# Per-step job placement in the batch pipeline: one slot generator shared by the PE, ACT and DVE streams, with a revised ACT order

A Trainium2 kernel in raw Bass, reviewed for correctness before it was run.

## The reference

~~~python
import numpy as np
import jax
import jax.numpy as jnp
def _softmax(x, axis=-1):
    return jax.nn.softmax(x, axis=axis)
def _gelu(x):
    return jax.nn.gelu(x, approximate=True)
def _silu(x):
    return jax.nn.silu(x)
def _sigmoid(x):
    return jax.nn.sigmoid(x)
def _layernorm(x, axis=-1, eps=1e-05):
    m = jnp.mean(x, axis=axis, keepdims=True)
    v = jnp.var(x, axis=axis, keepdims=True)
    return (x - m) / jnp.sqrt(v + eps)
def _scatter_add(tgt, idx, src, axis=0):
    return tgt.at[idx].add(src)
def _segment_sum(src, seg, n):
    return jax.ops.segment_sum(src, seg, n)
kernel_name = 'mk_decoder_postln_d1_seqx_r4_5c9d6a'
def setup_inputs(seed: int=0):
    np.random.seed(seed)
    _w = jnp.asarray
    def _rec_inputs():
        import jax
        import jax.numpy as jnp
        _rk = jax.random.key(seed)
        x = -0.0002928 + 1 * jax.random.normal(jax.random.fold_in(_rk, 1), (16, 256, 256), jnp.float32)
        _lenS = 256 - jax.random.randint(jax.random.fold_in(_rk, 7), (16,), 0, max(1, 256 // 4) + 1, jnp.int32)
        _lenS2 = 77 - jax.random.randint(jax.random.fold_in(_rk, 8), (16,), 0, max(1, 77 // 4) + 1, jnp.int32)
        _ctx_1024P = jax.random.normal(jax.random.fold_in(_rk, 11), (16, 16, 256), jnp.float32)
        _ctx_1024c = jax.random.dirichlet(jax.random.fold_in(_rk, 511), 0.3 * jnp.ones((16,), jnp.float32), (16, 77))
        _ctx_1024t = jnp.einsum('bsk,bkd->bsd', _ctx_1024c, _ctx_1024P)
        _ctx_1024t = _ctx_1024t * jax.lax.rsqrt(jnp.mean(jnp.square(_ctx_1024t)) + 1e-12) * 0.953939
        ctx_1024 = -1.39393e-06 + 0.999914 * (_ctx_1024t + 0.3 * jax.random.normal(jax.random.fold_in(_rk, 611), (16, 77, 256), jnp.float32))
        return (x, ctx_1024)
    x, ctx_1024 = _rec_inputs()
    def _L0_attn_setup():
        import jax, jax.numpy as jnp
        import numpy as np
        import math
        NUM_HEADS = 16
        SEGMENT_SIZE = 128
        DILATION = 2
        def hilbert_map(seq_len: int) -> np.ndarray:
            if seq_len <= 64:
                return np.arange(seq_len, dtype=np.int64)
            g = int(math.ceil(math.sqrt(seq_len)))
            fm = np.zeros(seq_len, dtype=np.int64)
            idx = 0
            for row in range(g):
                cols = range(g) if row % 2 == 0 else range(g - 1, -1, -1)
                for col in cols:
                    lp = row * g + col
                    if lp < seq_len and idx < seq_len:
                        fm[lp] = idx
                        idx += 1
            return fm
        key = jax.random.key(seed)
        k1, k2, k3 = jax.random.split(key, 3)
        B, S, D = (2, 2048, 256)
        x = jax.random.normal(k1, (B, S, D), dtype=jnp.float32)
        W_qkv = jax.random.normal(k2, (D, 3 * D), dtype=jnp.float32) * 0.02
        W_out = jax.random.normal(k3, (D, D), dtype=jnp.float32) * 0.02
        return {'x': x, 'W_qkv': W_qkv, 'W_out': W_out}
    _L0_attn_all = _L0_attn_setup()
    _L0_attn_in = {k: v for k, v in _L0_attn_all.items() if k in ('W_qkv', 'W_out')}
    del _L0_attn_all
    def _L0_xattn_setup():
        import jax, jax.numpy as jnp
        import numpy as np
        H = 16
        D_MODEL = 256
        D_K = D_MODEL // H
        key = jax.random.key(seed)
        ks = jax.random.split(key, 11)
        B, S = (2, 512)
        scale = 1.0 / np.sqrt(D_MODEL)
        inp = {'query': jax.random.normal(ks[0], (B, S, D_MODEL), dtype=jnp.float32), 'key': jax.random.normal(ks[1], (B, S, D_MODEL), dtype=jnp.float32), 'value': jax.random.normal(ks[2], (B, S, D_MODEL), dtype=jnp.float32), 'Wq': jax.random.normal(ks[3], (D_MODEL, D_MODEL), dtype=jnp.float32) * scale, 'bq': jnp.zeros((D_MODEL,), dtype=jnp.float32), 'Wk': jax.random.normal(ks[4], (D_MODEL, D_MODEL), dtype=jnp.float32) * scale, 'bk': jnp.zeros((D_MODEL,), dtype=jnp.float32), 'Wv': jax.random.normal(ks[5], (D_MODEL, D_MODEL), dtype=jnp.float32) * scale, 'bv': jnp.zeros((D_MODEL,), dtype=jnp.float32), 'Wo': jax.random.normal(ks[6], (D_MODEL, D_MODEL), dtype=jnp.float32) * scale, 'bo': jnp.zeros((D_MODEL,), dtype=jnp.float32)}
        return inp
    _L0_xattn_all = _L0_xattn_setup()
    _L0_xattn_in = {k: v for k, v in _L0_xattn_all.items() if k in ('Wq', 'bq', 'Wk', 'bk', 'Wv', 'bv', 'Wo', 'bo')}
    del _L0_xattn_all
    def _L0_ffn_setup():
        import jax, jax.numpy as jnp
        import numpy as np
        B, S, D, E, F = (2, 512, 256, 14, 512)
        key = jax.random.key(seed)
        k = jax.random.split(key, 4)
        h = jax.random.normal(k[0], (B, S, D), dtype=jnp.float32)
        router_w = jax.random.normal(k[1], (D, E), dtype=jnp.float32) * 0.02
        w1 = jax.random.uniform(k[2], (E, D, F), dtype=jnp.float32, minval=-1.0, maxval=1.0) * float(np.sqrt(6.0 / D))
        w2 = jax.random.uniform(k[3], (E, F, D), dtype=jnp.float32, minval=-1.0, maxval=1.0) * float(np.sqrt(6.0 / F))
        b1 = jnp.zeros((E, F), dtype=jnp.float32)
        b2 = jnp.zeros((E, D), dtype=jnp.float32)
        return {'h': h, 'router_w': router_w, 'w1': w1, 'b1': b1, 'w2': w2, 'b2': b2}
    _L0_ffn_all = _L0_ffn_setup()
    _L0_ffn_in = {k: v for k, v in _L0_ffn_all.items() if k in ('router_w', 'w1', 'b1', 'w2', 'b2')}
    del _L0_ffn_all
    return {'x': x, 'ctx_1024': ctx_1024, 'L0_attn_W_qkv': _L0_attn_in['W_qkv'], 'L0_attn_W_out': _L0_attn_in['W_out'], 'L0_xattn_Wq': _L0_xattn_in['Wq'], 'L0_xattn_bq': _L0_xattn_in['bq'], 'L0_xattn_Wk': _L0_xattn_in['Wk'], 'L0_xattn_bk': _L0_xattn_in['bk'], 'L0_xattn_Wv': _L0_xattn_in['Wv'], 'L0_xattn_bv': _L0_xattn_in['bv'], 'L0_xattn_Wo': _L0_xattn_in['Wo'], 'L0_xattn_bo': _L0_xattn_in['bo'], 'L0_ffn_router_w': _L0_ffn_in['router_w'], 'L0_ffn_w1': _L0_ffn_in['w1'], 'L0_ffn_b1': _L0_ffn_in['b1'], 'L0_ffn_w2': _L0_ffn_in['w2'], 'L0_ffn_b2': _L0_ffn_in['b2']}
def reference(x, ctx_1024, L0_attn_W_qkv, L0_attn_W_out, L0_xattn_Wq, L0_xattn_bq, L0_xattn_Wk, L0_xattn_bk, L0_xattn_Wv, L0_xattn_bv, L0_xattn_Wo, L0_xattn_bo, L0_ffn_router_w, L0_ffn_w1, L0_ffn_b1, L0_ffn_w2, L0_ffn_b2):
    import jax
    import jax.numpy as jnp
    def _L0_attn_ref(x, W_qkv, W_out):
        import jax, jax.numpy as jnp
        import numpy as np
        import math
        NUM_HEADS = 16
        SEGMENT_SIZE = 128
        DILATION = 2
        def hilbert_map(seq_len: int) -> np.ndarray:
            if seq_len <= 64:
                return np.arange(seq_len, dtype=np.int64)
            g = int(math.ceil(math.sqrt(seq_len)))
            fm = np.zeros(seq_len, dtype=np.int64)
            idx = 0
            for row in range(g):
                cols = range(g) if row % 2 == 0 else range(g - 1, -1, -1)
                for col in cols:
                    lp = row * g + col
                    if lp < seq_len and idx < seq_len:
                        fm[lp] = idx
                        idx += 1
            return fm
        B, S, Dm = x.shape
        H, Dh = (NUM_HEADS, Dm // NUM_HEADS)
        seg, dil = (SEGMENT_SIZE, DILATION)
        scale = Dh ** (-0.5)
        qkv = (x @ W_qkv).reshape(B, S, 3, H, Dh)
        q = jnp.transpose(qkv[:, :, 0], (0, 2, 1, 3))
        k = jnp.transpose(qkv[:, :, 1], (0, 2, 1, 3))
        v = jnp.transpose(qkv[:, :, 2], (0, 2, 1, 3))
        m = jnp.asarray(hilbert_map(S))
        q, k, v = (q[:, :, m], k[:, :, m], v[:, :, m])
        nseg = S // seg
        qs = q.reshape(B, H, nseg, seg, Dh)
        ks = k.reshape(B, H, nseg, seg, Dh)[:, :, :, ::dil]
        vs = v.reshape(B, H, nseg, seg, Dh)[:, :, :, ::dil]
        scores = jnp.einsum('bhnqd,bhnkd->bhnqk', qs, ks) * scale
        attn = jax.nn.softmax(scores, axis=-1)
        out = jnp.einsum('bhnqk,bhnkd->bhnqd', attn, vs).reshape(B, H, S, Dh)
        inv = jnp.argsort(m)
        out = out[:, :, inv]
        out = jnp.transpose(out, (0, 2, 1, 3)).reshape(B, S, Dm)
        return out @ W_out
    def _L0_xattn_ref(query, key, value, Wq, bq, Wk, bk, Wv, bv, Wo, bo):
        import jax, jax.numpy as jnp
        import numpy as np
        H = 16
        D_MODEL = 256
        D_K = D_MODEL // H
        B, S, _ = query.shape
        def proj(x, W, b):
            y = jnp.einsum('bsd,ed->bse', x, W) + b
            return y.reshape(B, -1, H, D_K).transpose(0, 2, 1, 3)
        q = proj(query, Wq, bq)
        k = proj(key, Wk, bk)
        v = proj(value, Wv, bv)
        scores = jnp.einsum('bhqd,bhkd->bhqk', q, k) / jnp.sqrt(jnp.float32(D_K))
        p = jax.nn.softmax(scores, axis=-1)
        ctx = jnp.einsum('bhqk,bhkd->bhqd', p, v)
        ctx = ctx.transpose(0, 2, 1, 3).reshape(B, S, H * D_K)
        out = jnp.einsum('bsd,ed->bse', ctx, Wo) + bo
        return out
    def _L0_ffn_ref(h, router_w, w1, b1, w2, b2):
        import jax, jax.numpy as jnp
        import numpy as np
        B, S, D, E, F = (2, 512, 256, 14, 512)
        Bb, Ss, Dd = h.shape
        x = h.reshape(-1, Dd)
        logits = x @ router_w
        assignments = jnp.argmax(logits, axis=-1)
        probs = jax.nn.softmax(logits, axis=-1)
        weights = jnp.take_along_axis(probs, assignments[:, None], axis=1)[:, 0]
        hid = jnp.einsum('nd,edf->nef', x, w1) + b1
        hid = jax.nn.gelu(hid, approximate=False)
        all_out = jnp.einsum('nef,efd->ned', hid, w2) + b2
        sel = jnp.take_along_axis(all_out, assignments[:, None, None], axis=1)[:, 0, :]
        moe_out = (sel * weights[:, None]).reshape(Bb, Ss, Dd)
        return moe_out
    x = _layernorm(x + _L0_attn_ref(x, L0_attn_W_qkv, L0_attn_W_out), axis=-1)
    x = _layernorm(x + _L0_xattn_ref(x, ctx_1024, ctx_1024, L0_xattn_Wq, L0_xattn_bq, L0_xattn_Wk, L0_xattn_bk, L0_xattn_Wv, L0_xattn_bv, L0_xattn_Wo, L0_xattn_bo), axis=-1)
    x = _layernorm(x + _L0_ffn_ref(x, L0_ffn_router_w, L0_ffn_w1, L0_ffn_b1, L0_ffn_w2, L0_ffn_b2), axis=-1)
    return x
_drawn_inputs = setup_inputs
def setup_inputs(seed=0):
    import zlib
    import numpy as np
    out = dict(_drawn_inputs(seed))
    spreads = {'L0_xattn_bq': (0.0, 0.1),
     'L0_xattn_bk': (0.0, 0.8),
     'L0_xattn_bv': (0.0, 0.1),
     'L0_xattn_bo': (0.0, 0.1),
     'L0_ffn_b1': (0.0, 0.668),
     'L0_ffn_b2': (0.0, 0.665)}
    factors = {'L0_attn_W_qkv': 2.84, 'L0_attn_W_out': 2.678}
    for name, (base, spread) in spreads.items():
        noise = np.random.default_rng([zlib.crc32(name.encode()), seed]).standard_normal(out[name].shape)
        drawn = base * np.exp(spread * noise) if base else spread * noise
        out[name] = jnp.asarray(drawn.astype(out[name].dtype))
    for name, factor in factors.items():
        out[name] = (out[name] * factor).astype(out[name].dtype)
    return out
~~~

## The kernel before

This version deadlocked:

~~~text
DeadlockException: Deadlock detected!
simulate(): machine quiescent with 5 timeline(s) still parked — deadlock:
  core 0 I-3365: parked on SemWait { wait: SyncWait { sync_type: semaphore, id: 119, ant_name: Some("r_done_a"), wait_mode: sem_ge_imm, wait_value: Some(3), wait_reg: None }, receive_overhead_ns: 4 }
  core 0 I-4819: parked on SemWait { wait: SyncWait { sync_type: semaphore, id: 121, ant_name: Some("pv_done_a"), wait_mode: sem_ge_imm, wait_value: Some(3), wait_reg: None }, receive_overhead_ns: 11 }
  core 0 I-6104: parked on SemWait { wait: SyncWait { sync_type: semaphore, id: 170, ant_name: Some("mean_done1"), wait_mode: sem_ge_imm, wait_value: Some(3), wait_reg: None }, receive_overhead_ns: 8 }
  core 0 I-691: parked on SemWait { wait: SyncWait { sync_type: semaphore, id: 161, ant_name: Some("taken_vx"), wait_mode: sem_ge_imm, wait_value: Some(1), wait_reg: None }, receive_overhead_ns: 12 }
  core 0 I-80: parked on SemWait { wait: SyncWait { sync_type: semaphore, id: 139, ant_name: Some("computed_xT"), wait_mode: sem_ge_imm, wait_value: Some(6), wait_reg: None }, receive_overhead_ns: 0 }
  Core 0: PE waits for DVE, DVE waits for PE.
  The program has branches, so an instruction said to be still to come may never run.
[cut]
~~~

Parts that the change does not touch are left out, as marked.

~~~python
from contextlib import ExitStack
import concourse.bass as bass
import numpy as np
from concourse import mybir
P = 128
F32 = mybir.dt.float32
U32 = mybir.dt.uint32
I32 = mybir.dt.int32
ALU = mybir.AluOpType
ACT = mybir.ActivationFunctionType
AX = mybir.AxisListType.X
EPS = 1e-5
class Signal:
    def __init__(self, sem, per, unit=1):
        self.sem, self.per, self.unit = sem, per, unit
    def at(self, b, k=None):
        k = self.per - 1 if k is None else k
        return (b * self.per + (k + 1)) * self.unit
def wait(eng, sig, b, k=None):
    if isinstance(b, int) and b < 0:
        return
    eng.wait_ge(sig.sem, sig.at(b, k))
def decoder_layer(nc, x, ctx_in, w_qkv, w_out, wq, bq, wk, bk, wv, bv, wo, bo, router_w, w1, b1, w2, b2, out):
    B, S, D = x.shape
    K2 = ctx_in.shape[1]
    E, _, F = w1.shape
    H = 16
    DH = D // H
    SEG = 128
    NSEG = S // SEG
    KEYS = SEG // 2
    KC = D // P
    FC = F // P
    HH = H // KC
    NT = B * S // P
    TPB = S // P
    NTILE = NT + E - 1
    SCALE = float(DH) ** -0.5
    CH = -(-HH * K2 // P)
    LASTROWS = HH * K2 - (CH - 1) * P
# ... lines 41 to 45 left out
    with ExitStack() as top:
        def alloc(stack, name, shape, dt=F32):
            return stack.enter_context(nc.sbuf_tensor(name, shape, dt))
        def psum(name, shape):
            return top.enter_context(nc.psum_tensor(name, shape, F32))
        def signal(name, per, unit=1):
            return Signal(top.enter_context(nc.semaphore(name)), per, unit)
# ... lines 53 to 65 left out
        with ExitStack() as part1:
# ... lines 67 to 89 left out
            den = sb1("den", [P, 2, H])
            rden = sb1("rden", [P, 2, H])
            rden_s = sb1("rden_s", [P, 2, H, DH])
            r_s = sb1("r_s", [P, 2 * P])
# ... lines 94 to 113 left out
            x2T = sb1("x2T", [P, KC, S])
        w_raw = [prob, probT]
        NG = NT * E
        XR = 4
# ... lines 118 to 166 left out
        x2_dram = nc.dram_tensor("x2_rows", (B * S, D), F32, kind="Internal").ap()
# ... lines 168 to 179 left out
        UN = {"a": 2, "x": 4}
# ... lines 181 to 193 left out
        JN = {"xT": 2, "q": 2, "k": 1, "v": 2, "oa": 2, "x1T": 2, "ctxT": 1, "kx": 1, "qx": 2, "vx": 3, "ox": 2,
# ... lines 195 to 210 left out
        dve2 = signal("dve2", 1)
        exp2_done = signal("exp2_done", 1)
        counts_done = signal("counts_done", 1)
        hot_done = signal("hot_done", 1)
        entry_done = signal("entry_done", 1)
        hot_used = signal("hot_used", 1)
        table_done = signal("table_done", 1)
        table_ready = signal("table_ready", 1)
        f_names = ("idx_g_made", "idx_s_made", "xgT_done", "xgT_copied", "h_done", "h_copied", "hT_done", "gelu_done", "y_done",
                   "bias_added", "res_done", "st3_done", "mv3_done", "ve3_done", "rs3_done", "ln3_done")
        f = {n: signal(n, 1) for n in f_names}
        gathered = [signal(f"gathered{m}", 1, 16) for m in range(XR)]
        b2_loaded = [signal(f"b2_loaded{m}", 1, 16) for m in range(XR)]
        stored = [signal(f"stored{m}", 1, 16) for m in range(XR)]
        def wait_ring(eng, ring, g, m, behind=0):
            wait(eng, ring[(m - behind) % XR], g + (m - behind) // XR)
        def exists(b):
            return not isinstance(b, int) or 0 <= b < B
        JOBS = [
            [("ctxT", 0, 2), ("ox", 0, 3), ("x1T", 1, 2), ("kx", 0, 2)],
            [("qx", 0, 2), ("qx", 1, 2), ("x2T", 0, 3)],
            [("vx", 0, 2), ("ox", 1, 3), ("vx", 1, 2), ("vx", 2, 2)],
            [("xT", 0, 0), ("oa", 0, 1), ("xT", 1, 0), ("rt", 0, 3)],
            [("q", 0, 0), ("oa", 1, 1), ("k", 0, 0), ("q", 1, 0)],
            [("v", 0, 0), ("x2T", 1, 3), ("v", 1, 0), ("x1T", 0, 1), ("rt", 1, 3)],
        ]
        PE_ORDER = ("scores", "job", "probT", "job", "attend")
        ACT_ORDER = ("job", "probT", "spread", "rden", "job", "exp")
        DVE_ORDER = ("softmax", "denominator", "layernorm", "normalise")
        LN_STEPS = {4: (1, 0), 5: (1, 1), 1: (2, 0), 3: (2, 1)}
        FLAT = [j for step in JOBS for j in step]
        assert len(FLAT) % 2 == 0
        UNITS = [("a", 0), ("a", 1), ("x", 0), ("x", 1), ("x", 2), ("x", 3)]
        LAG = {"a": 1, "x": 2}
        LAST_LAG = 3
        FIRST_FULL = LAST_LAG + 1
        def job_before(n, i):
            for back in range(2, 4 * len(FLAT), 2):
                m, it = (n - back) % len(FLAT), i + (n - back) // len(FLAT)
                if exists(it - FLAT[m][2]):
                    return FLAT[m][0], FLAT[m][1], it - FLAT[m][2]
            return None
        def unit_at(n, i):
            it = i + n // 6
            kind, k = UNITS[n % 6]
            return kind, k, it - LAG[kind], (n % 6) % 2
        def unit_before(n, i, by):
            for back in range(by, 24, by):
                u = unit_at(n - back, i)
                if exists(u[2]):
                    return u[:3]
            return None
        def wait_for(eng, signals, event):
            if event is not None:
                wait(eng, signals[event[0]], event[2], event[1])
        def bank_of(n):
            return ps_m[:, n % 2, 0:256]
        def jobs_of(step, i):
            start = sum(len(s) for s in JOBS[:step])
            for n, (job, k, lag) in enumerate(JOBS[step], start):
                if exists(i - lag):
                    yield n, job, k, i - lag
        block = top.enter_context(nc.Block())
        DVE_LEXP, DVE_ONEHOT, POOL2 = 3, 7, 4
        out_rows = out.rearrange("b s d -> (b s) d")
        def tail_of_part1(eng):
            for sig in part1_signals:
                wait(eng, sig, B - 1)
        N_LOADS = 12
        def for_tiles(eng, one, extra):
            first, last = 2 * XR, (NTILE - 2) // XR * XR
            for j in range(first):
                one(j, j // XR, j % XR)
            with eng.Fori(first // XR, last // XR) as g:
                for m in range(XR):
                    one(g * XR + m, g, m)
            for j in range(last, NTILE + extra):
                one(j, j // XR, j % XR)
        def loop_batches(eng, iteration):
            for i in range(FIRST_FULL):
                iteration(eng, i)
            with eng.Fori(FIRST_FULL, B) as i:
                iteration(eng, i)
            for i in range(B, B + LAST_LAG):
                iteration(eng, i)
        def settled(eng):
            eng.sem_inc(carried.sem, 1)
        def sp_iteration(sp, i):
            p, a, c, z = i, i - 1, i - 2, i - 3
            if exists(a):
                wait(sp, taken["oa"], a - 1, 1)
                sp.dma_start(xres[:], x_tiles(a)).then_inc(xres_loaded.sem, 16)
                wait(sp, computed["ctxT"], a - 1)
                sp.dma_start(ctx_s[0:K2, :], row_of(ctx_in, a)).then_inc(ctx_loaded.sem, 16)
            if exists(z):
                wait(sp, ln_done[2], z, 0)
                sp.dma_start(x2_tile(z, 0), x2s[:, 0, :]).then_inc(x2_stored[0].sem, 16)
                wait(sp, ln_done[2], z, 1)
                sp.dma_start(x2_tile(z, 1), x2s[:, 1, :]).then_inc(x2_stored[1].sem, 16)
            if not isinstance(i, int) or i < B - 1:
                wait(sp, computed["xT"], p)
                sp.dma_start(xs[:], x_tiles(p + 1)).then_inc(x_loaded.sem, 16)
# ... lines 313 to 323 left out
        def load_experts(sp, e):
            if isinstance(e, int):
                d1, d2, s1, s2 = w1s[:, e], w2s[:, e], w1[e], w2[e]
            else:
                d1 = w1s[:, bass.ds(e, 1)].rearrange("p a c f -> p (a c) f")
                d2 = w2s[:, bass.ds(e, 1)].rearrange("p a c f -> p (a c) f")
# ... lines 330 to 334 left out
        def _(sp):
# ... lines 336 to 338 left out
            load(wqkv_s[:], w_qkv.rearrange("(c p) n -> p c n", p=P))
            for n, w in enumerate((wq, wk, wv, wo)):
                raw = w_raw[n // 2][:, n % 2, 0:KC * D].rearrange("p (c d) -> p c d", c=KC)
                load(raw, w.rearrange("(c p) d -> p c d", p=P))
# ... lines 343 to 360 left out
            def b2_load(j, g, m):
                e = sp.value_load(e_i[0:1, j:j + 1] if isinstance(j, int) else e_i[0:1, bass.ds(j, 1)],
                                  min_val=0, max_val=E - 1)
                wait(sp, f["bias_added"], j - XR)
# ... lines 365 to 369 left out
        def pe_scores(pe, n, i):
            kind, k, b, par = unit_at(n, i)
            if not exists(b):
                return
            wait_for(pe, sub_done, unit_before(n, i, 1))
            if kind == "a":
                wait(pe, taken["q"], b)
                wait(pe, kblk_made, b)
                for h in range(KC):
                    last = nc.tensor.matmul(ps_s[:, h, :], qT[:, h, k * SEG:(k + 1) * SEG],
                                            kblk[:, h, k].rearrange("p h k -> p (h k)"), start=True, stop=True)
            else:
                wait(pe, taken["qx"], b)
                wait(pe, kxblk_made, b)
                t, h = k // 2, k % 2
                for q in range(2):
                    last = nc.tensor.matmul(ps_s[:, q, 0:4 * K2], qxT[:, h, t * P:(t + 1) * P],
                                            kxblk[:, h, 4 * q:4 * q + 4].rearrange("p h k -> p (h k)"),
                                            start=True, stop=True)
            last.then_inc(sc_done[kind].sem, 1)
        def pe_probT(pe, n, i):
            kind, k, b, par = unit_at(n, i)
            if not exists(b):
                return
            wait(pe, exp_done[kind], b, k)
            wait_for(pe, pT_copied, unit_before(n, i, 1))
            width = H * KEYS if kind == "a" else HH * K2
            for c in range(-(-width // P)):
                cols = min(P, width - c * P)
# ... lines 399 to 401 left out
        def pe_attend(pe, n, i):
            kind, k, b, par = unit_at(n, i)
            if not exists(b):
                return
            wait_for(pe, norm_done, unit_before(n, i, 1))
            wait(pe, spread_done[kind], b, k)
            for h in range(KC if kind == "a" else 1):
                last = transpose(ps_r[:, h * P:(h + 1) * P],
                                 rden_s[:, par, h * HH:(h + 1) * HH].rearrange("p h d -> p (h d)"))
            last.then_inc(r_done[kind].sem, 1)
            wait(pe, pT_copied[kind], b, k)
            if kind == "a":
                wait(pe, taken["v"], b)
                for pair in range(H // 2):
                    g, h = pair % 4, pair // 4
                    last = nc.tensor.matmul(ps_o[32 * g:32 * g + 32, h * P:(h + 1) * P],
                                            vA[:, k, 32 * pair:32 * pair + 32],
                                            probT[:, par, pair * P:(pair + 1) * P], start=True, stop=True)
            else:
                wait(pe, taken["vx"], b)
                h = k % 2
                for part in range(2):
                    for g in range(HH // 2):
                        c = 2 * g * K2 // P + part
                        rows = LASTROWS if c == CH - 1 else P
                        off = 32 * (g - G0[c])
                        last = nc.tensor.matmul(ps_o[32 * g:32 * g + 32, 0:P], vX[0:rows, c, h, off:off + 32],
                                                probT[0:rows, par, c * P:(c + 1) * P],
                                                start=(part == 0), stop=(part == 1))
            last.then_inc(pv_done[kind].sem, 1)
        def pe_job(pe, n, job, k, b, i):
            dst = bank_of(n)
            wait_for(pe, taken, job_before(n, i))
# ... lines 435 to 456 left out
            elif job == "q":
                wait(pe, taken["xT"], b)
                last = project(lambda c: wqkv_s[:, c, cols], lambda c: xT[:, c, :])
            elif job == "k":
                for h in range(KC):
                    last = project(lambda c: wqkv_s[:, c, D + h * P:D + (h + 1) * P],
                                   lambda c: xkT[:, c, :, 0, :], dst[:, h * P:], P)
            elif job == "v":
                wait(pe, taken["xT"], b)
                last = project(lambda c: xkT[:, c, k].rearrange("p w k -> p (w k)"),
                               lambda c: wqkv_s[:, c, 2 * D:3 * D])
            elif job == "oa":
                wait(pe, norm_done["a"], b, k)
                last = project(lambda c: oTa[:, c, cols], lambda c: wout_s[:, c, :])
            elif job == "qx":
                wait(pe, taken["x1T"], b)
                last = project(lambda c: wT[:, 0, c, cols], lambda c: x1T[:, c, :])
            elif job == "kx":
                wait(pe, taken["ctxT"], b)
                for h in range(KC):
                    last = project(lambda c: wT[:, 1, c, h * P:(h + 1) * P],
                                   lambda c: ctxT3[:, c].rearrange("p r k -> p (r k)")[:, 0:P], dst[:, h * P:], P)
            elif job == "vx":
                wait(pe, taken["ctxT"], b)
                for m, ch in enumerate(range(2 * k, min(2 * k + 2, CH))):
                    off = ch * P % K2
                    last = project(
                        lambda c: ctxT3[:, c].rearrange("p r k -> p (r k)")[:, off:off + P],
                        lambda c: wT[:, 2, c].rearrange("p (h j) -> p h j", h=KC)[:, :, 32 * G0[ch]:32 * G0[ch] + 64],
                        dst[:, m * P:], P)
            elif job == "ox":
                wait(pe, norm_done["x"], b, 2 * k + 1)
                last = project(lambda c: oTx[:, c, cols], lambda c: wT[:, 3, c, :])
            elif job == "rt":
                wait(pe, taken["x2T"], b, k)
                last = project(lambda c: x2T[:, c, cols], lambda c: router_s[:, c, :], dst, 64)
            last.then_inc(computed[job].sem, 1)
        def pe_iteration(pe, i):
            for s in range(6):
                jobs = list(jobs_of(s, i))
                for what in PE_ORDER:
                    if what == "scores":
                        pe_scores(pe, s, i)
                    elif what == "probT":
                        pe_probT(pe, s - 1, i)
                    elif what == "attend":
                        pe_attend(pe, s - 2, i)
                    elif what == "job" and jobs:
                        pe_job(pe, *jobs.pop(0), i)
                for job in jobs:
                    pe_job(pe, *job, i)
        @block.tensor
        def _(pe):
            pe.wait_ge(w_loaded.sem, 16 * N_LOADS)
            pe.wait_ge(consts_ready.sem, 1)
            for n in range(4):
                raw = w_raw[n // 2][:, n % 2, 0:KC * D].rearrange("p (c d) -> p c d", c=KC)
                ps = (ps_s, ps_t)[n // 2][:, n % 2, :]
                for c in range(KC):
                    for r in range(KC):
                        last = transpose(ps[:, c * D + r * P:c * D + (r + 1) * P], raw[:, r, c * P:(c + 1) * P])
            nc.tensor.transpose(ps_o[:, 0:E * FC], oTa[0:E * FC, 0, 0:P],
                                ident[0:E * FC, 0:E * FC]).then_inc(wT_ready.sem, 1)
            pe.wait_ge(wT_drained.sem, 1)
            for c in range(KC):
                last = nc.tensor.matmul(ps_m[:, 0, 0:D], bv_s[:, c:c + 1].to_broadcast([P, P]), wT[:, 3, c, :],
                                        start=(c == 0), stop=(c == KC - 1))
            last.then_inc(wT_ready.sem, 1)
            pe.wait_ge(bo_ready.sem, 1)
            loop_batches(pe, pe_iteration)
            pe.wait_ge(pool2.sem, POOL2)
            pe.wait_ge(dve2.sem, DVE_ONEHOT)
            hot = onehot[:].rearrange("p t e -> p (t e)")
            nc.tensor.matmul(ps_s[:, 0, 0:NG], tri[:], hot, start=True, stop=True)
            nc.tensor.matmul(ps_s[:, 1, 0:NG], ones[:], hot, start=True, stop=True).then_inc(counts_done.sem, 1)
            pe.wait_ge(entry_done.sem, 1)
            for t in range(NT):
                pe.wait_ge(hot_done.sem, t + 1)
# ... lines 535 to 545 left out
            def expert_of(j):
                return pe.value_load(e_i[0:1, j:j + 1] if isinstance(j, int) else e_i[0:1, bass.ds(j, 1)],
                                     min_val=0, max_val=E - 1)
            def one(j, g, m):
                if not isinstance(j, int) or 1 <= j <= NTILE:
                    wait(pe, f["h_copied"], j - 1)
                    wait(pe, f["gelu_done"], j - 3)
# ... lines 553 to 555 left out
                    last.then_inc(f["hT_done"].sem, 1)
                if not isinstance(j, int) or j < NTILE:
                    e = expert_of(j)
                    wait(pe, f["xgT_copied"], j)
# ... lines 560 to 564 left out
                    last.then_inc(f["h_done"].sem, 1)
                if not isinstance(j, int) or j + 1 < NTILE:
                    gathered_rows(j + 1, g + (m + 1) // XR, (m + 1) % XR)
                if not isinstance(j, int) or 1 <= j <= NTILE:
                    e = expert_of(j - 1)
                    wait(pe, f["gelu_done"], j - 1)
# ... lines 571 to 578 left out
        def act_probT(act, n, i):
            kind, k, b, par = unit_at(n, i)
            if not exists(b):
                return
            wait(act, pT_done[kind], b, k)
            wait_for(act, pv_done, unit_before(n, i, 2))
            if kind == "a":
                last = nc.scalar.copy(probT[:, par, :], ps_t[:].rearrange("p b n -> p (b n)"))
            else:
                nc.scalar.copy(probT[:, par, 0:512], ps_t[:, 0, :])
                last = nc.scalar.copy(probT[0:LASTROWS, par, 512:640], ps_t[0:LASTROWS, 1, 0:P])
            last.then_inc(pT_copied[kind].sem, 1)
        def act_spread(act, n, i):
            kind, k, b, par = unit_at(n, i)
            if not exists(b):
                return
            heads = H if kind == "a" else HH
            wait(act, rec_done[kind], b, k)
            wait_for(act, r_done, unit_before(n, i, 2))
            nc.scalar.copy(rden_s[:, par, 0:heads],
                           rden[:, par, 0:heads, None].to_broadcast([P, heads, DH])).then_inc(
                               spread_done[kind].sem, 1)
        def act_rden(act, n, i):
            kind, k, b, par = unit_at(n, i)
            if not exists(b):
                return
            wait(act, r_done[kind], b, k)
            wait_for(act, norm_done, unit_before(n, i, 1))
            width = KC * P if kind == "a" else P
            nc.scalar.copy(r_s[:, 0:width], ps_r[:, 0:width]).then_inc(r_copied[kind].sem, 1)
        def act_exp(act, n, i):
            kind, k, b, par = unit_at(n, i)
            if not exists(b):
                return
            width = H * KEYS if kind == "a" else HH * K2
            wait(act, sub_done[kind], b, k)
            nc.scalar.activation(prob[:, par, 0:width], prob[:, par, 0:width], ACT.Exp,
                                 scale=SCALE).then_inc(exp_done[kind].sem, 1)
        def act_take(act, n, job, k, b):
            src = bank_of(n)
            wait(act, computed[job], b, k)
# ... lines 620 to 643 left out
                    last = nc.scalar.copy(dst[rows, :, o, :], s4[rows, :, o, :])
            elif job == "x1T":
                wait(act, computed["qx"], b - 1)
                last = nc.scalar.copy(x1T[:, :, cols], pair)
            elif job == "ctxT":
                wait(act, computed["kx"], b - 1)
                wait(act, computed["vx"], b - 1)
                for c in range(KC):
                    last = nc.scalar.copy(ctxT3[:, c], pair[:, c, None, 0:K2].to_broadcast([P, 3, K2]))
            elif job == "kx":
                wait(act, kxblk_made, b - 1)
                for c in range(KC):
                    last = nc.scalar.activation(kxT[:, c, :], pair[:, c, 0:K2], ACT.Identity, bias=bk_s[:, c:c + 1])
            elif job == "qx":
                wait(act, sc_done["x"], b - 1)
                last = nc.scalar.activation(qxT[:, k, :], src, ACT.Identity, bias=bq_s[:, k:k + 1])
            elif job == "x2T":
                wait(act, computed["rt"], b - 1, k)
                last = nc.scalar.copy(x2T[:, :, cols], pair)
            elif job == "rt":
                t = b * TPB + k
                dst = logits[:, t, :] if isinstance(t, int) else logits[:, bass.ds(t, 1), :].rearrange("p a e -> p (a e)")
                last = nc.scalar.copy(dst, src[:, 0:E])
            last.then_inc(taken[job].sem, 1)
        BY_DVE = ("oa", "ox", "vx")
        def act_iteration(act, i):
            for s in range(6):
                mine = [j for j in jobs_of(s, i) if j[1] not in BY_DVE]
                for what in ACT_ORDER:
                    if what == "probT":
                        act_probT(act, s - 1, i)
                    elif what == "rden":
                        act_rden(act, s - 2, i)
                    elif what == "spread":
                        act_spread(act, s - 1, i)
                    elif what == "exp":
                        act_exp(act, s, i)
                    elif what == "job" and mine:
                        act_take(act, *mine.pop(0))
                for job in mine:
                    act_take(act, *job)
        @block.scalar
        def _(act):
            act.wait_ge(wT_ready.sem, 1)
            for n in range(4):
                ps = (ps_s, ps_t)[n // 2][:, n % 2, :]
                nc.scalar.copy(wT[:, n].rearrange("p c d -> p (c d)"), ps)
            nc.scalar.copy(b1t[:], ps_o[:, 0:E * FC]).then_inc(wT_drained.sem, 1)
            act.wait_ge(consts_ready.sem, 1)
            loop_batches(act, act_iteration)
            act.wait_ge(dve2.sem, DVE_LEXP)
            nc.scalar.activation(lexp[:].rearrange("p t e -> p (t e)"), tmp_a[:].rearrange("p t e -> p (t e)"),
                                 ACT.Exp).then_inc(exp2_done.sem, 1)
            act.wait_ge(table_ready.sem, 2)
            def rows_copy(j, m):
                wait(act, f["xgT_done"], j)
                wait(act, f["h_done"], j - 2)
                nc.scalar.copy(xgT[:, m % 2, :], ps_or[:, m % 2, 0:D]).then_inc(f["xgT_copied"].sem, 1)
            def one(j, g, m):
                if not isinstance(j, int) or 1 <= j <= NTILE:
                    e = act.value_load(e_i[0:1, j - 1:j] if isinstance(j, int) else e_i[0:1, bass.ds(j - 1, 1)],
                                       min_val=0, max_val=E - 1)
                    wait(act, f["hT_done"], j - 1)
                    wait(act, f["y_done"], j - 3)
                    for c in range(FC):
                        last = nc.scalar.activation(hT[:, (m - 1) % 2, c, :],
                                                    ps_t[:, (m - 1) % 2, c * P:(c + 1) * P], ACT.Gelu,
                                                    bias=b1t[:, bass.ds(e * FC + c, 1)])
                    last.then_inc(f["gelu_done"].sem, 1)
                if not isinstance(j, int) or j + 1 < NTILE:
                    rows_copy(j + 1, m + 1)
            rows_copy(0, 0)
# ... lines 716 to 725 left out
        def dve_softmax(dve, n, i):
            kind, k, b, par = unit_at(n, i)
            if not exists(b):
                return
            s, p, _, m, mb = unit_views(kind, par)
# ... lines 731 to 735 left out
        def dve_denominator(dve, n, i):
            kind, k, b, par = unit_at(n, i)
            if not exists(b):
                return
            heads, width = (H, KEYS) if kind == "a" else (HH, K2)
            wait(dve, exp_done[kind], b, k)
            nc.vector.tensor_reduce(den[:, par, 0:heads],
# ... lines 743 to 745 left out
            wait_for(dve, spread_done, unit_before(n, i, 2))
            nc.vector.reciprocal(rden[:, par, 0:heads], den[:, par, 0:heads]).then_inc(rec_done[kind].sem, 1)
        def dve_normalise(dve, n, i):
            kind, k, b, par = unit_at(n, i)
            if not exists(b):
                return
            wait(dve, pv_done[kind], b, k)
            wait(dve, r_copied[kind], b, k)
            if kind == "a":
                wait(dve, computed["oa"], b - 1, k)
                last = nc.vector.tensor_tensor(oTa[:, :, k * SEG:(k + 1) * SEG],
                                               ps_o[:, 0:256].rearrange("p (c n) -> p c n", c=KC),
                                               r_s[:].rearrange("p (c n) -> p c n", c=KC), ALU.mult)
            else:
                t, h = k // 2, k % 2
                wait(dve, computed["ox"], b - 1, t)
                last = nc.vector.tensor_tensor(oTx[:, h, t * P:(t + 1) * P], ps_o[:, 0:P], r_s[:, 0:P], ALU.mult)
            last.then_inc(norm_done[kind].sem, 1)
        def dve_take(dve, n, job, k, b):
            src = bank_of(n)
            wait(dve, computed[job], b, k)
            if job == "vx":
# ... lines 768 to 773 left out
                return
            which = 1 if job == "oa" else 2
            s = sums(which, k)
            q = 2 * (which - 1) + k
            if job == "oa":
                wait(dve, xres_loaded, b)
                add = xres[:, k, :]
            else:
                wait(dve, x1r_made, b)
                add = x1r[:, k, :]
            nc.vector.tensor_tensor(s[:], src, add, ALU.add).then_inc(taken[job].sem, 1)
            wait(dve, taken[job], b, k)
            nc.vector.bn_stats(st[:, q, :], s[:]).then_inc(stats_done[which].sem, 1)
            wait(dve, stats_done[which], b, k)
            wait(dve, eps_added[which], b - 1, k)
            settled(dve)
            nc.vector.bn_aggr(mv[:, q, :], st[:, q, :]).then_inc(mean_done[which].sem, 1)
        def sums(which, k):
            return ((sum1, sum1b), (sum2, sum2b))[which - 1][k]
        def dve_layernorm(dve, which, k, b):
            if not exists(b):
                return
            q = 2 * (which - 1) + k
            wait(dve, rstd_done[which], b, k)
            if which == 1:
                wait(dve, computed["x1T"], b - 1, 1)
                wait(dve, x1r_made, b - 1)
                dst = x1
            else:
                wait(dve, computed["x2T"], b - 1, k)
                wait(dve, x2_stored[k], b - 1)
                dst = x2s
            nc.vector.tensor_scalar(dst[:, k, :], sums(which, k)[:], mv[:, q, 0:1], rstd[:, q:q + 1],
                                    ALU.subtract, ALU.mult).then_inc(ln_done[which].sem, 1)
        def dve_iteration(dve, i):
            for s in range(6):
                mine = [j for j in jobs_of(s, i) if j[1] in BY_DVE]
                for what in DVE_ORDER:
                    if what == "denominator":
                        dve_denominator(dve, s - 1, i)
                    elif what == "softmax":
                        dve_softmax(dve, s, i)
                    elif what == "layernorm" and s in LN_STEPS:
                        which, k = LN_STEPS[s]
                        dve_layernorm(dve, which, k, i - (1 if which == 1 else 3))
                    elif what == "normalise":
                        dve_normalise(dve, s - 2, i)
                    elif what == "job" and mine:
                        dve_take(dve, *mine.pop(0))
                for job in mine:
                    dve_take(dve, *job)
        @block.vector
        def _(dve):
            nc.vector.memset(vA[:].rearrange("p s d -> p (s d)"), 0.0)
            nc.vector.memset(router_s[:, :, E:], 0.0)
            nc.vector.memset(eps[:], EPS)
            nc.vector.memset(neg_half[:], -0.5).then_inc(dve2.sem, 1)
            dve.wait_ge(wT_ready.sem, 2)
            dve.wait_ge(w_loaded.sem, 16 * N_LOADS)
            nc.vector.tensor_tensor(bo_s[:], ps_m[:, 0, 0:D], bo_s[:], ALU.add).then_inc(bo_ready.sem, 1)
            dve.wait_ge(consts_ready.sem, 1)
            loop_batches(dve, dve_iteration)
            chain = [1]
            def link(ins):
                chain[0] += 1
                ins.then_inc(dve2.sem, 1)
                dve.wait_ge(dve2.sem, chain[0])
                return chain[0]
            flat = lambda t: t[:].rearrange("p a b -> p (a b)")
            tail_of_part1(dve)
            dve.wait_ge(pool2.sem, POOL2)
            link(nc.vector.tensor_reduce(lmax[:], logits[:], axis=AX, op=ALU.max))
            n = link(nc.vector.tensor_tensor(tmp_a[:], logits[:], lmax[:, :, None].to_broadcast([P, NT, E]),
                                             ALU.subtract))
            assert n == DVE_LEXP
            link(nc.vector.tensor_tensor(onehot[:], logits[:], lmax[:, :, None].to_broadcast([P, NT, E]),
                                         ALU.is_equal))
            link(nc.vector.tensor_tensor(onehot[:], onehot[:], rev[:, None, :].to_broadcast([P, NT, E]), ALU.mult))
# ... lines 852 to 904 left out
            def one(j, g, m):
                if not isinstance(j, int) or 2 <= j <= NTILE + 1:
                    q, r = (m - 2) % 2, (m - 2) % XR
                    wait(dve, f["y_done"], j - 2)
# ... lines 909 to 912 left out
                    gates = (table[:, 1, j - 2:j - 1] if isinstance(j, int)
                             else table[:, 1, bass.ds(j - 2, 1)])
                    nc.vector.scalar_tensor_tensor(ys[:, q, :], yb[:, q, :], gates, xg[:, r, :], ALU.mult,
                                                   ALU.add).then_inc(f["res_done"].sem, 1)
# ... lines 917 to 920 left out
                    nc.vector.bn_aggr(mv3[:, q, :], st3[:, q, :]).then_inc(f["mv3_done"].sem, 1)
                if not isinstance(j, int) or j < NTILE:
                    wait(dve, f["h_done"], j)
                    wait(dve, f["hT_done"], j - 2)
                    nc.vector.tensor_copy(hs[:, m % 2, :], ps_s[:, m % 2, :]).then_inc(f["h_copied"].sem, 1)
                if not isinstance(j, int) or 2 <= j <= NTILE + 1:
                    q, r = (m - 2) % 2, (m - 2) % XR
                    wait(dve, f["rs3_done"], j - 2)
# ... lines 929 to 931 left out
            for_tiles(dve, one, 3)
        def pool_rstd(pool, which, k, b):
            if not exists(b):
                return
            q = 2 * (which - 1) + k
            wait(pool, mean_done[which], b, k)
            wait(pool, ln_done[which], b - 1, k)
            nc.gpsimd.tensor_tensor(ve[:, q:q + 1], mv[:, q, 1:2], eps[:], ALU.add).then_inc(eps_added[which].sem, 1)
            wait(pool, eps_added[which], b, k)
            nc.gpsimd.tensor_tensor(rstd[:, q:q + 1], ve[:, q:q + 1], neg_half[:], ALU.pow).then_inc(
                rstd_done[which].sem, 1)
        def pool_iteration(pool, i):
            p, a, c, z = i, i - 1, i - 2, i - 3
            pool_rstd(pool, 2, 0, z)
            if exists(c):
                wait(pool, taken["kx"], c)
                wait(pool, sc_done["x"], c - 1)
# ... lines 949 to 952 left out
            pool_rstd(pool, 2, 1, z)
            if exists(c):
                wait(pool, ln_done[1], c)
                wait(pool, taken["ox"], c - 1)
# ... lines 957 to 959 left out
            pool_rstd(pool, 1, 1, a)
            if exists(p):
                wait(pool, taken["k"], p)
                wait(pool, sc_done["a"], p - 1)
# ... lines 964 to 1052 left out
_INS = ["x", "ctx_1024", "L0_attn_W_qkv", "L0_attn_W_out", "L0_xattn_Wq", "L0_xattn_bq", "L0_xattn_Wk",
        "L0_xattn_bk", "L0_xattn_Wv", "L0_xattn_bv", "L0_xattn_Wo", "L0_xattn_bo", "L0_ffn_router_w", "L0_ffn_w1",
        "L0_ffn_b1", "L0_ffn_w2", "L0_ffn_b2"]
def kernel(**inputs):
# ... lines 1057 to 1060 left out
    for name in _INS:
        a = np.ascontiguousarray(inputs[name])
        arrays[f"in_{name}"] = a
        args.append(nc.dram_tensor(f"in_{name}", a.shape, mybir.dt.from_np(a.dtype), kind="ExternalInput").ap())
    shape = inputs["x"].shape
    args.append(nc.dram_tensor("out", shape, mybir.dt.float32, kind="ExternalOutput").ap())
# ... lines 1067 to 1070 left out
~~~

## The change

Each step of the batch pipeline mixes attention units with projection and transpose jobs, and every engine must visit them in an agreed order. The change gives each job a fixed place in its step through `step_of`. A job whose batch does not exist during fill or drain then leaves its place empty, and later jobs no longer move forward into it. ACT also runs its exponential before its second job. The fill and drain iterations therefore keep the order of the full iteration, so jobs that reuse a PSUM bank stay behind the attention work their release depends on.

~~~diff
--- before.py
+++ after.py
@@ -234,9 +234,9 @@
             [("q", 0, 0), ("oa", 1, 1), ("k", 0, 0), ("q", 1, 0)],
             [("v", 0, 0), ("x2T", 1, 3), ("v", 1, 0), ("x1T", 0, 1), ("rt", 1, 3)],
         ]
         PE_ORDER = ("scores", "job", "probT", "job", "attend")
-        ACT_ORDER = ("job", "probT", "spread", "rden", "job", "exp")
+        ACT_ORDER = ("job", "probT", "spread", "rden", "exp")
         DVE_ORDER = ("softmax", "denominator", "layernorm", "normalise")
         LN_STEPS = {4: (1, 0), 5: (1, 1), 1: (2, 0), 3: (2, 1)}
         FLAT = [j for step in JOBS for j in step]
         assert len(FLAT) % 2 == 0
@@ -264,13 +264,19 @@
             if event is not None:
                 wait(eng, signals[event[0]], event[2], event[1])
         def bank_of(n):
             return ps_m[:, n % 2, 0:256]
-        def jobs_of(step, i):
+        def step_of(order, step, i, mine=lambda job: True):
             start = sum(len(s) for s in JOBS[:step])
-            for n, (job, k, lag) in enumerate(JOBS[step], start):
-                if exists(i - lag):
-                    yield n, job, k, i - lag
+            jobs = [(n, job, k, lag) for n, (job, k, lag) in enumerate(JOBS[step], start) if mine(job)]
+            places = list(order) + ["job"] * (len(jobs) - order.count("job"))
+            for what in places:
+                if what != "job":
+                    yield what, None
+                elif jobs:
+                    n, job, k, lag = jobs.pop(0)
+                    if exists(i - lag):
+                        yield what, (n, job, k, i - lag)
         block = top.enter_context(nc.Block())
         DVE_LEXP, DVE_ONEHOT, POOL2 = 3, 7, 4
         out_rows = out.rearrange("b s d -> (b s) d")
         def tail_of_part1(eng):
@@ -492,20 +498,17 @@
                 last = project(lambda c: x2T[:, c, cols], lambda c: router_s[:, c, :], dst, 64)
             last.then_inc(computed[job].sem, 1)
         def pe_iteration(pe, i):
             for s in range(6):
-                jobs = list(jobs_of(s, i))
-                for what in PE_ORDER:
+                for what, job in step_of(PE_ORDER, s, i):
                     if what == "scores":
                         pe_scores(pe, s, i)
                     elif what == "probT":
                         pe_probT(pe, s - 1, i)
                     elif what == "attend":
                         pe_attend(pe, s - 2, i)
-                    elif what == "job" and jobs:
-                        pe_job(pe, *jobs.pop(0), i)
-                for job in jobs:
-                    pe_job(pe, *job, i)
+                    else:
+                        pe_job(pe, *job, i)
         @block.tensor
         def _(pe):
             pe.wait_ge(w_loaded.sem, 16 * N_LOADS)
             pe.wait_ge(consts_ready.sem, 1)
@@ -667,22 +670,19 @@
             last.then_inc(taken[job].sem, 1)
         BY_DVE = ("oa", "ox", "vx")
         def act_iteration(act, i):
             for s in range(6):
-                mine = [j for j in jobs_of(s, i) if j[1] not in BY_DVE]
-                for what in ACT_ORDER:
+                for what, job in step_of(ACT_ORDER, s, i, lambda j: j not in BY_DVE):
                     if what == "probT":
                         act_probT(act, s - 1, i)
                     elif what == "rden":
                         act_rden(act, s - 2, i)
                     elif what == "spread":
                         act_spread(act, s - 1, i)
                     elif what == "exp":
                         act_exp(act, s, i)
-                    elif what == "job" and mine:
-                        act_take(act, *mine.pop(0))
-                for job in mine:
-                    act_take(act, *job)
+                    else:
+                        act_take(act, *job)
         @block.scalar
         def _(act):
             act.wait_ge(wT_ready.sem, 1)
             for n in range(4):
@@ -806,23 +806,21 @@
             nc.vector.tensor_scalar(dst[:, k, :], sums(which, k)[:], mv[:, q, 0:1], rstd[:, q:q + 1],
                                     ALU.subtract, ALU.mult).then_inc(ln_done[which].sem, 1)
         def dve_iteration(dve, i):
             for s in range(6):
-                mine = [j for j in jobs_of(s, i) if j[1] in BY_DVE]
-                for what in DVE_ORDER:
+                for what, job in step_of(DVE_ORDER, s, i, lambda j: j in BY_DVE):
                     if what == "denominator":
                         dve_denominator(dve, s - 1, i)
                     elif what == "softmax":
                         dve_softmax(dve, s, i)
-                    elif what == "layernorm" and s in LN_STEPS:
-                        which, k = LN_STEPS[s]
-                        dve_layernorm(dve, which, k, i - (1 if which == 1 else 3))
+                    elif what == "layernorm":
+                        which, k = LN_STEPS.get(s, (0, 0))
+                        if which:
+                            dve_layernorm(dve, which, k, i - (1 if which == 1 else 3))
                     elif what == "normalise":
                         dve_normalise(dve, s - 2, i)
-                    elif what == "job" and mine:
-                        dve_take(dve, *mine.pop(0))
-                for job in mine:
-                    dve_take(dve, *job)
+                    else:
+                        dve_take(dve, *job)
         @block.vector
         def _(dve):
             nc.vector.memset(vA[:].rearrange("p s d -> p (s d)"), 0.0)
             nc.vector.memset(router_s[:, :, E:], 0.0)
~~~

## The check

The check is the build for the chip, then a run in the instruction-level simulator with its race detector on. The run must end, and the outputs must be finite and agree with the reference within bounds. The ways it can end:

A. it passes
B. a data race: two accesses to the same memory (SBUF, PSUM or DRAM) that nothing orders, a PSUM bank conflict among them
C. a semaphore race: a wait that different increments can meet, or an increment or clear that is not ordered with a wait and can change what the wait sees
D. deadlock or hang: instructions wait on each other for ever, whether the build finds the cycle, the simulator stops, or the run times out
E. NaN or inf turns up in an output or on the way
F. wrong values: finite, but they differ from the reference by more than the check allows
G. a read of memory that was never written or still holds another tile's data, or an access out of bounds
H. the build refuses the kernel: no space, an operand or instruction that the hardware rules do not allow, or a check of the builder such as low-precision accumulation
I. the chip stops the program with an error

## The review, before the run

**The old stop.** PE was parked on `taken_vx >= 1`. At i=2, step 2, `ox 1` has lag 3 and does not exist. The old `jobs.pop(0)` therefore pulled `vx 1` (n=9) in front of `attend`.

`vx 1` waits for `taken` of `vx 0` (n=7, same bank). DVE takes `vx 0` only after `normalise(0)`, which waits for the attend of that step. That closed the cycle.

`step_of` now pops the missing `ox 1` without yielding. PE runs scores, `vx 0`, probT, attend, `vx 1`, `vx 2`, and the cycle is gone.

**Full iteration, PE against DVE releases.** The PE jobs that need a DVE take from their own step all sit after `attend`:
- `kx` (n=3) needs `ox 0`.
- `vx 1` needs `vx 0`, and `vx 2` needs `ox 1`.
- `rt 0` (n=14) needs `oa 0`.
- `q 1` (n=18) needs `oa 1`.

The jobs in PE's second place need only earlier steps:
- `ox 0` needs the previous `rt 1`, and `qx 1` needs `kx`.
- `ox 1` needs `x2T 0`, and `oa 0` needs `vx 2`.
- `oa 1` needs `rt 0`, and `x2T 1` needs `q 1`.

**ACT order.** `exp(s)` waits for `sub_done(s)`. That comes from DVE's first action in the step, which follows PE's first action. The first ACT job of a step is always PE's first job, or is absent. `rden(s-2)` waits for an attend that itself needs spread and probT results only from the step before. Moving `exp` ahead of the second job adds no backward edge.

**Fill.**
- i=0: `xT 1` waits for `xT 0`.
- i=1: `x1T 0` (n=22) skips `x2T 1` and waits for `q 1`.
- i=2: `kx` skips to `v 1` of i=1, and `vx 2` skips to `qx 0`.

All of these come earlier in the order.

**Drain.**
- i=16, step 3: ACT's first place (`xT 0`) stays empty, so `rt 0` remains after `rden` and `exp`. The old code would have put it first, with `rt 0` needing `oa 0`, then `normalise(1)`, then `rden(1)`.
- i=16: `x2T 1` waits for `oa 1`, and `rt 1` for `vx 1`.
- i=18: `x2T 0` goes back to `x2T 1` of i=17, and `rt 1` to `ox 0`.

Inside `Fori(4, B)` every lag up to 3 gives a valid batch, so n-2 is always the right predecessor.

**Pool and SP.**
- Pool's chain is `rstd(2,0)`, the kx block, `rstd(2,1)`, x1r, the first-layernorm rstds, then the k block. It needs DVE steps 0, 2, 3 and 4 in that order.
- The layernorm steps 1, 3, 4 and 5 come after what they need.
- SP loads `xres` and `ctx_s` an iteration or some steps before use.

**Counts.** `computed` and `taken` are each incremented by one engine in (b, k) order. That includes `x1T`, whose k=0 is at i=b+1 step 5 and whose k=1 is at i=b+2 step 0.

**Buffers.** Reuse is guarded by semaphores and does not lean on ACT order:
- `ps_m` by `wait_for(pe, taken, job_before(n, i))`.
- `ps_s` by `sub_done`, `ps_t` by `pT_copied`, and `ps_r` and `ps_o` by `norm_done`.
- `probT` by `pv_done` two units back, `rden_s` by `r_done`, and `r_s` by `norm_done`.

The two job banks are distinct, so ACT or DVE reads one while PE writes the other.

**Python.** A negative list multiplier yields an empty list. The filter receives the job name. The tuple unpacks to the old call signatures. `LN_STEPS.get(s, (0, 0))` skips steps 0 and 2.

**Numerics.** No arithmetic changed. In the visible matmuls that write PSUM in quadrants, the accumulation groups open together lie in different quadrants, which the Trainium skill's PSUM page allows.

**Least trusted.** The earlier run stopped at i=2, so it says nothing about the dynamic loop, the drain or the expert phase. Some waits in the omitted parts of `pe_job`, `act_take` and `dve_softmax` cannot be read. SP's prefetch of `x_tiles(p + 1)` must not run at i=15 with a symbolic index; its loop bounds are not shown. The visible expert-phase waits form no cycle.

A 70%, B 7%, C 3%, D 9%, E 1%, F 5%, G 3%, H 1%, I 1%

Forecast: A

## The result

The version passed the check.

## Why

**What the earlier stop pins down.** In the earlier version PE's order in a step was `("scores", "job", "probT", "job", "attend")`, with jobs drawn from a list already stripped of absent batches.

At i=2, step 2, `("ox", 1, 3)` has batch -1. The list was therefore `vx 0`, `vx 1`, `vx 2`, and `vx 1` (n=9) took the second place, before `attend`. DVE's code in that step is softmax, denominator, normalise, then the take of `vx 0`.

So PE's waiter stands before its attend, and DVE's take stands after its normalise. PE's `vx 1` waits through `wait_for(pe, taken, job_before(n, i))` for `vx 0`, which is `taken_vx` >= 1. DVE cannot reach that take, because normalise of unit 0 (kind a, batch 1, k 0) waits for `pv_done_a` >= (1*2+1) = 3, which PE's attend would raise. ACT's `rden` waits for `r_done_a` >= 3, raised by the same attend. All three values are in the printed message.

**Why it now holds.** `step_of` assigns places first and tests existence afterwards: `n, job, k, lag = jobs.pop(0)`, then `if exists(i - lag):`. The absent `ox 1` uses up the second place, and `vx 1` comes after `attend`. Applying `exists` inside the list comprehension would bring the old stop back.

**The drain has the same shape.** With B=16, step 3 of i=16 has no `xT` jobs. Under the old rule PE would have placed `rt 0` (n=14) in its second place, before attend, waiting for `oa 0` (n=12), which DVE takes after normalising. ACT would have placed `rt 0` ahead of `rden`. The earlier run stopped before this point, so the old drain is not run. Fixed places keep `rt 0` last on both engines.

**The shared job banks.** `bank_of(n)` uses `n % 2`, and `FLAT` holds 24 entries, so parity survives the wrap between iterations. `step_of` yields jobs in rising n, and `job_before` steps back by two over absent jobs, so each PE write waits for the previous reader of its bank.

**Counts.** `computed` and `taken` rise once per job in (b, k) order. `x1T` spans iterations: k=0 at i=b+1, step 5, and k=1 at i=b+2, step 0. The next batch's k=0 comes at step 5 of i=b+2, so the count stays in order.

**Division of takes.** The filter `lambda j: j not in BY_DVE` receives the job's name through `mine(job)`. Passing it the whole tuple would have made ACT take every job, including those that DVE takes.

**ACT's order.** `exp` now precedes ACT's second job. It waits for `sub_done` from DVE's first action in the step, which follows PE's first action, so it adds no backward edge.

**What is not settled.** Placement and the ACT order changed together, and each alone is not run, so neither run shows whether the ACT change was needed. Order in the lines left out is supported only by the pass itself.

## On a chip

The two runs above were in the simulator, so behaviour on a chip is not run. The PSUM page says that two engines in one bank and quadrant at once raise an error on silicon, and this kernel guards against that with its choice of banks and its hand-placed semaphores. Nothing shown gives its timing on a chip or confirms its results there.

## The review in hindsight

The forecast was right. The deciding step was reading the old message back to one job: `taken_vx` >= 1 is `vx 1` waiting for `vx 0` at i=2, placed before `attend` because `ox 1` was absent. The review then replayed the new order. In the full iteration it listed the same-bank predecessor n-2 of the five jobs that wait for a DVE take of their own step and of the six jobs in PE's second place, 11 of the 24, and it listed selected ones in fill and drain. That covered the kind of cycle that had stopped the earlier run.

Working i=16, step 3 on ACT was also worth doing, since the earlier run had stopped long before it. The review could have added that PE, too, would have placed `rt 0` before its attend there under the old rule, which closes a cycle between PE and DVE alone.

One flaw is real. "The visible expert-phase waits form no cycle" is stated without any chain worked out, although that phase had not been reached in the run shown. The pass bears the statement out, but the review did not earn it.

## What to carry to other kernels

In a software pipeline whose engines follow a fixed order of work, an item that is absent during fill or drain should leave its place empty. If later items slide forward, one may land before the very work that its release depends on. When such an order changes, replay the first and last iterations with real indices on every engine, not only the steady state. A run that stops in the fill says nothing about the drain.
